# A change to a kernel

A Trainium2 kernel in raw Bass. Each change is traced through the code before it is run; then its result is given, and at the end why.

## The inputs

From the reference program:

~~~python
kernel_name = 'mk_conv_preact_d2_conv_nchw32_r4_a6f6dc'
_drawn_inputs = setup_inputs
def setup_inputs(seed: int=0):
    np.random.seed(seed)
    _w = jnp.asarray
    def _rec_inputs():
        import jax
        import jax.numpy as jnp
        _gk = jax.random.key(seed)
        x = -0.0003482 + 1 * jax.random.normal(jax.random.fold_in(_gk, 1), (16, 32, 48, 48), jnp.float32)
        return x
    x = _rec_inputs()
    def _L0_conv_setup():
        import jax, jax.numpy as jnp
        import numpy as np
        K = 9
        PAD = 4
        N_OUT, C_IN = (32, 32)
        def _gaussian_kernels(weight, k):
            sx, sy = (weight[..., 0], weight[..., 1])
            rad = weight[..., 2] / 180.0 * jnp.pi
            c, s = (jnp.cos(rad), jnp.sin(rad))
            sx2, sy2 = (sx * sx, sy * sy)
            a = c * c * sx2 + s * s * sy2
            b = c * s * (sx2 - sy2)
            d = s * s * sx2 + c * c * sy2
            det = a * d - b * b
            ia, ib, id_ = (d / det, -b / det, a / det)
            ax = jnp.arange(k, dtype=jnp.float32) - k // 2
            xx = ax[None, :]
            yy = ax[:, None]
            q = ia[..., None, None] * (xx * xx) + 2.0 * ib[..., None, None] * (xx * yy) + id_[..., None, None] * (yy * yy)
            ker = jnp.exp(-0.5 * q)
            return ker / jnp.sum(ker, axis=(-2, -1), keepdims=True)
        key = jax.random.key(seed)
        k1, k2, k3, k4, k5 = jax.random.split(key, 5)
        x = jax.random.normal(k1, (16, C_IN, 48, 48), jnp.float32)
        sx = jax.random.uniform(k2, (N_OUT, C_IN), jnp.float32, 0.2, 4.0)
        sy = jax.random.uniform(k3, (N_OUT, C_IN), jnp.float32, 0.2, 4.0)
        th = jax.random.uniform(k4, (N_OUT, C_IN), jnp.float32, 0.0, 2.0 * np.pi)
        weight = jnp.stack([sx, sy, th], axis=-1)
        bias = jax.random.normal(k5, (N_OUT,), jnp.float32) * 0.01
        return {'x': x, 'weight': weight, 'bias': bias}
    _L0_conv_all = _L0_conv_setup()
    _L0_conv_in = {k: v for k, v in _L0_conv_all.items() if k in ('weight', 'bias')}
    del _L0_conv_all
    def _L1_conv_setup():
        import jax, jax.numpy as jnp
        import numpy as np
        key = jax.random.key(seed)
        k1, k2 = jax.random.split(key)
        x = jax.random.normal(k1, (8, 32, 63, 63), dtype=jnp.float32)
        weight = jax.random.normal(k2, (32, 32, 5, 5), dtype=jnp.float32)
        return {'x': x, 'weight': weight}
    _L1_conv_all = _L1_conv_setup()
    _L1_conv_in = {k: v for k, v in _L1_conv_all.items() if k in ('weight',)}
    del _L1_conv_all
    return {'x': x, 'L0_conv_weight': _L0_conv_in['weight'], 'L0_conv_bias': _L0_conv_in['bias'], 'L1_conv_weight': _L1_conv_in['weight']}
def setup_inputs(seed=0):
    import zlib
    import numpy as np
    out = dict(_drawn_inputs(seed))
    spreads = {}
    factors = {'L0_conv_bias': 8.0}
    for name, (base, spread) in spreads.items():
        noise = np.random.default_rng([zlib.crc32(name.encode()), seed]).standard_normal(out[name].shape)
        drawn = base * np.exp(spread * noise) if base else spread * noise
        out[name] = jnp.asarray(drawn.astype(out[name].dtype))
    for name, factor in factors.items():
        out[name] = (out[name] * factor).astype(out[name].dtype)
    return out
~~~

## The kernel

This version passes the check below. Parts that the changes do not touch are left out, as marked.

~~~python
from contextlib import ExitStack
import numpy as np
import concourse.bass as bass
from concourse import mybir
ALU = mybir.AluOpType
ACT = mybir.ActivationFunctionType
AX_X = mybir.AxisListType.X
F32 = mybir.dt.float32
F16 = mybir.dt.float16
BF16 = mybir.dt.bfloat16
I32 = mybir.dt.int32
RMAX = bass.bass_isa.ReduceOp.max
P = 128
B, C, H, W = 16, 32, 48, 48
RB = P // C
T = H // RB
IMG = 2
# ... lines 18 to 21 left out
U = W // 3
OUTN = T * IMG * U
STREAMS = (1, 2, 0, 3, 4)
K1, K2 = 9, 5
PAD1 = 4
G1, G2 = 3, 2
KB1, KB2 = 3, 2
U1, U2 = U + G1 - 1, U + G2 - 1
W1 = 3 * (U1 - 1) + 5
# ... lines 31 to 42 stand in the diff
W2SRC = (5, 6, 0, 11, 0)
W2COUNT = (2, 4, 6, 8, 9)
SMALL = 10
XDMA, ZDMA = RB, 6
def table_constants():
    kr = np.arange(P)[:, None] // C
    e = np.arange(NE)[None, :]
    yy = (RB * (e // RB) - e % RB + kr - PAD1).astype(np.float32)
# ... lines 51 to 57 stand in the diff
            return ctx.enter_context(nc.sbuf_tensor(name, shape, dt))
        def sem(name):
            return ctx.enter_context(nc.semaphore(name))
        X = sb("X", [P, NP * PAIR])
        P1 = sb("P1", [P, R1, W1])
        Z = sb("Z", [P, R2, W])
# ... lines 64 to 68 left out
        wh = {1: sb("wh1", [P, 5, G1 * KB1 * P], F16), 2: sb("wh2", [P, 5, G2 * KB2 * P], F16)}
        wl = {1: sb("wl1", [P, 5, G1 * KB1 * P], F16), 2: sb("wl2", [P, 5, G2 * KB2 * P], F16)}
# ... lines 71 to 77 stand in the diff
        sums = {1: sb("sums1", [P, 4]), 2: sb("sums2", [P, 4])}
        mom = {1: sb("mom1", [P, 2, IMG]), 2: sb("mom2", [P, 2, IMG])}
        msq = {1: sb("msq1", [P, IMG]), 2: sb("msq2", [P, IMG])}
        var = {1: sb("var1", [P, IMG]), 2: sb("var2", [P, IMG])}
        vare = {1: sb("vare1", [P, IMG]), 2: sb("vare2", [P, IMG])}
        std = {1: sb("std1", [P, IMG]), 2: sb("std2", [P, IMG])}
# ... lines 84 to 92 stand in the diff
        rnd2 = sb("rnd2", [P, 2, C])
        frac = sb("frac", [P, 2, C])
# ... lines 95 to 98 left out
        bt = sb("bt", [P, NE, C])
        ca = pre[2][:, :, 0:NE * C]
        ak = sb("ak", [P, 4, C])
        arg = sb("arg", [P, K1, NE * C])
        ker = arg
        gt = sb("gt", [P, 5, G1 * NE * C])
# ... lines 105 to 111 stand in the diff
        wmax = sb("wmax", [P, 1])
        wall = sb("wall", [P, 1])
# ... lines 114 to 122 stand in the diff
        prm_loaded = sem("prm_loaded")
        bias_loaded = sem("bias_loaded")
        stage_loaded = sem("stage_loaded")
        z_loaded = sem("z_loaded")
        stored = sem("stored")
        pads_zero = sem("pads_zero")
        stage_zero = sem("stage_zero")
        consts_set = sem("consts_set")
        sums_done = {1: sem("sums1_done"), 2: sem("sums2_done")}
        stat_mm = {1: sem("stat1_mm"), 2: sem("stat2_mm")}
        small = {1: sem("small1"), 2: sem("small2")}
        std_done = {1: sem("std1_done"), 2: sem("std2_done")}
        norm_done = {1: sem("norm1_done"), 2: sem("norm2_done")}
        pre_done = {1: sem("pre1_done"), 2: sem("pre2_done")}
        s_done = {1: sem("s1_done"), 2: sem("s2_done")}
        hi_done = {1: sem("hi1_done"), 2: sem("hi2_done")}
        lo_done = {1: sem("lo1_done"), 2: sem("lo2_done")}
        conv_mm = {1: sem("conv1_mm"), 2: sem("conv2_mm")}
        m1_read = {1: sem("m1_read1"), 2: sem("m1_read2")}
        mid_done = {1: sem("mid1_done"), 2: sem("mid2_done")}
        res_done = {1: sem("res1_done"), 2: sem("res2_done")}
        out_done = {1: sem("out1_done"), 2: sem("out2_done")}
        dve_w = sem("dve_w")
        pool_w = sem("pool_w")
# ... lines 147 to 152 stand in the diff
        wmax_done = sem("wmax_done")
        def pair(n):
# ... lines 155 to 157 left out
        def cols(n, v):
            return pair(n).rearrange("p (r u v) -> p (r u) v", u=U, v=3)[:, :, v]
# ... lines 160 to 175 left out
                return tiles(s32, 1, 3, 1)
            return tiles(s32, c, j, j)
# ... lines 178 to 188 stand in the diff
                return
            eng.wait_ge(s, v)
        MARK = {}
        def pre_sum(nce, eng, c, n, i):
            j = PRESUM[i]
            a, b, op = ((1, 2, ALU.add), (1, 2, ALU.subtract), (0, 2, ALU.subtract), (4, 2, ALU.subtract))[i]
# ... lines 195 to 202 left out
        def _(sp):
            def rows(dram, n):
                return dram[bass.ds(n * IMG, IMG)].rearrange("m c (t k) x -> k c t m x", k=RB)
            def load(n):
                for k in range(RB):
                    dst = pair(n)[k * C:(k + 1) * C].rearrange("p (t m x) -> p t m x", t=T, m=IMG)
                    sp.dma_start(dst, rows(x, n)[k]).then_inc(x_loaded, 16)
            def store(n):
                sp.wait_ge(out_done[2], 5 * n + 5)
                for k in range(RB):
                    src = pair(n)[k * C:(k + 1) * C].rearrange("p (t m x) -> p t m x", t=T, m=IMG)
                    sp.dma_start(rows(out, n)[k], src).then_inc(stored, 16)
            def shift(n):
                RW = IMG * W
                zf = Z[:, :, :].rearrange("p r x -> p (r x)")
                src = pair(n)
                sp.wait_ge(out_done[1], 5 * n + 5)
                wait(sp, norm_done[2], n)
                sp.dma_start(zf[C:P, 0:PAIR], src[0:P - C, :]).then_inc(z_loaded, 16)
                sp.dma_start(zf[0:C, RW:RW + PAIR], src[P - C:P, :]).then_inc(z_loaded, 16)
                ends = ((0, 0, 1), (1, T, H - 2), (2, T, H - 3), (3, T, 2))
                for k, t, r in ends:
                    kr, tr = r % RB, r // RB
                    sp.dma_start(zf[k * C:(k + 1) * C, t * RW:(t + 1) * RW],
                                 src[kr * C:(kr + 1) * C, tr * RW:(tr + 1) * RW]).then_inc(z_loaded, 16)
# ... lines 228 to 232 left out
            for k in range(RB):
                sp.dma_start(stage[k * C:(k + 1) * C, :, k * K2:k * K2 + K2 * K2],
                             w1.rearrange("o c i j -> c o (i j)")).then_inc(stage_loaded, 16)
# ... lines 236 to 257 left out
            sp.wait_ge(stored, 16 * RB * NP)
        @block.vector
        def _(dve):
            count = [0]
            def done(ins):
                count[0] += 1
                ins.then_inc(dve_w, 1)
            def stage_end():
                dve.wait_ge(dve_w, count[0])
            tt, ts, stt = nc.vector.tensor_tensor, nc.vector.tensor_scalar, nc.vector.scalar_tensor_tensor
            def angles():
                dve.wait_ge(prm_loaded, 16 * RB)
# ... lines 270 to 278 left out
            def covariance():
                mul = ALU.mult
# ... lines 281 to 307 left out
            def exponents():
                mul = ALU.mult
                dve.wait_ge(tab_loaded, 16)
                def rows(v):
# ... lines 312 to 327 left out
                def next_exponent():
# ... lines 329 to 331 left out
                    if t is not None:
                        k = t - PAD1
                        done(stt(arg[:, t, :], btf, float(k), ca[:, abs(k) - 1, :], mul, ALU.add))
                        if t % 3 == 2:
                            MARK["exponents", t // 3] = count[0]
# ... lines 337 to 386 stand in the diff
                                             apply_absolute_value=True))
                MARK["largest2"] = count[0]
            def layer2_scale():
                dve.wait_ge(wmax_done, 1)
                done(ts(wclamp[:, :], wall[:, :], 1e-30, None, ALU.max))
                stage_end()
# ... lines 393 to 403 stand in the diff
                m = 0
# ... lines 405 to 415 stand in the diff
                wait(dve, norm_done[c], IMG * n)
                nc.vector.tensor_copy(mom[c][:, :, :].rearrange("p a b -> p (a b)"), STAT[c]).then_inc(small[c], 1)
                mean, ex2 = mom[c][:, 0, :], mom[c][:, 1, :]
                at = SMALL * n
                fill()
                dve.wait_ge(small[c], at + 1)
                stt(msq[c][:, :], mean, -1.0, mean, ALU.mult, ALU.mult).then_inc(small[c], 1)
                fill()
                dve.wait_ge(small[c], at + 2)
                tt(var[c][:, :], ex2, msq[c][:, :], ALU.add).then_inc(small[c], 1)
                fill()
                dve.wait_ge(small[c], at + 3)
                ts(vare[c][:, :], var[c][:, :], 0.0, EPS, ALU.max, ALU.add).then_inc(small[c], 1)
# ... lines 429 to 431 left out
                nc.vector.reciprocal(rcp[c][:, :], std[c][:, :]).then_inc(small[c], 1)
                fill()
                dve.wait_ge(small[c], at + 5)
                stt(msq[c][:, :], vare[c][:, :], 1.0 / (X_SCALE * X_SCALE), rcp[c][:, :], ALU.mult, ALU.mult).then_inc(small[c], 1)
                fill()
                dve.wait_ge(small[c], at + 6)
                tt(var[c][:, :], msq[c][:, :], rcp[c][:, :], ALU.mult).then_inc(small[c], 1)
                fill()
                dve.wait_ge(small[c], at + 7)
                ts(msq[c][:, :], var[c][:, :], -0.5, 1.5, ALU.mult, ALU.add).then_inc(small[c], 1)
                fill()
                dve.wait_ge(small[c], at + 8)
                tt(gsc[c][:, :], msq[c][:, :], rcp[c][:, :], ALU.mult).then_inc(small[c], 1)
                fill()
                dve.wait_ge(small[c], at + 9)
                stt(gof[c][:, :], mean, -1.0, gsc[c][:, :], ALU.mult, ALU.mult).then_inc(small[c], 1)
            def stream3(c, n):
                dve.wait_ge(norm_done[c], IMG * (n + 1))
                wait(dve, lo_done[c], 5 * n)
                tt(tiles(s32, c, 3, 3), dcol(c, 3, 3), dcol(c, 1, 3), ALU.subtract).then_inc(s_done[c], 1)
            def make_stream(c, n, i):
# ... lines 453 to 456 left out
                a, t_, dst = tiles(s32, c, 3, j), tiles(pre, c, i, j), tiles(s32, c, j, j)
                if j == 1:
                    tt(dst, a, t_, ALU.subtract).then_inc(s_done[c], 1)
                elif j == 2:
                    stt(dst, t_, 3.0, a, ALU.mult, ALU.add).then_inc(s_done[c], 1)
                elif j == 0:
                    stt(dst, t_, 2.0, a, ALU.mult, ALU.add).then_inc(s_done[c], 1)
                else:
                    stt(dst, a, -2.0, t_, ALU.mult, ALU.add).then_inc(s_done[c], 1)
            def low_half(c, n, k):
                j = STREAMS[k]
                dve.wait_ge(hi_done[c], 5 * n + k + 1)
                tt(half(lo, c, j), full(c, j), half(hi, c, j), ALU.subtract).then_inc(lo_done[c], 1)
# ... lines 470 to 518 stand in the diff
                make_stream(c, n, 0)
                make_stream(c, n, 1)
                low_half(c, n, 0)
                make_stream(c, n, 2)
                low_half(c, n, 1)
                make_stream(c, n, 3)
            def streams_alone(c, n):
# ... lines 526 to 531 left out
                own_stream(c, n, 3)
            def step(n, prep, ahead, first=False, last=False):
                if last:
                    streams_alone(2, n - 1)
                elif not first:
                    streams_ahead(2, n - 1)
# ... lines 538 to 549 stand in the diff
                if not last:
                    add_m0(1, n)
                if prep:
                    low_half(1, n + 1, 2)
                if not last:
                    add_m3(1, n)
                if prep:
                    low_half(1, n + 1, 3)
                if not last:
                    add_m4(1, n)
# ... lines 560 to 581 stand in the diff
                step(n, True, True)
            step(NP - 2, True, False)
            step(NP - 1, False, False)
            step(NP, False, False, last=True)
        @block.scalar
        def _(act):
            for k in range(2, RB):
                act.dma_start(prm[k * C:(k + 1) * C], w0.rearrange("o c j -> c o j")).then_inc(prm_loaded, 16)
            act.dma_start(tab[:, :], tables).then_inc(tab_loaded, 16)
            def channel_sums(c, n):
                if c == 1:
                    act.wait_ge(x_loaded, 16 * XDMA * (n + 1))
                else:
                    act.wait_ge(out_done[1], 5 * n + 5)
                wait(act, stat_mm[c], n)
                waste = junk[:, c - 1, :].rearrange("p (t x) -> p t x", t=T)
                for i in range(2 * IMG):
                    if i == 0:
                        wait(act, sums_done[c], 2 * IMG * n)
                        addressed(act)
                    else:
                        act.wait_ge(sums_done[c], 2 * IMG * n + i)
                        addressed(act)
                    nc.scalar.activation(waste, image(n, i % IMG), (ACT.Identity, ACT.Square)[i // IMG],
                                         accum_out=sums[c][:, i:i + 1]).then_inc(sums_done[c], 1)
            def standard_deviation(c, n):
                act.wait_ge(small[c], SMALL * n + 4)
                nc.scalar.activation(std[c][:, :], vare[c][:, :], ACT.Sqrt,
                                     scale=1.0 / (X_SCALE * X_SCALE)).then_inc(std_done[c], 1)
            def normalise1(n):
                act.wait_ge(small[1], SMALL * (n + 1))
                wait(act, s_done[1], 5 * n)
                wait(act, pre_done[1], 4 * n)
                act.wait_ge(pads_zero, 1)
                addressed(act)
                for i in range(IMG):
                    dst = P1[:, :, :].rearrange("p (t m) x -> p t m x", m=IMG)[:, :, i, PAD1:PAD1 + W]
                    nc.scalar.activation(dst, image(n, i), ACT.Identity, bias=gof[1][:, i:i + 1],
                                         scale=gsc[1][:, i:i + 1]).then_inc(norm_done[1], 1)
            def normalise2(n):
# ... lines 622 to 625 left out
                for i in range(IMG):
                    src = Z[:, :, :].rearrange("p (t m) x -> p t m x", m=IMG)[:, :, i, :]
                    dst = P2[:, :, :].rearrange("p (t m) x -> p t m x", m=IMG)[:, :, i, :]
                    for d0, d1, ds_, s0, s1, ss in ((1, 1 + W, 1, 0, W, 1), (0, W2, W2 - 1, 1, 3, 1),
                                                    (W + 1, W + 3, 1, W - 2, W - 4, -1)):
                        ins = nc.scalar.activation(dst[:, :, d0:d1:ds_], src[:, :, s0:s1:ss], ACT.Identity,
                                                   bias=gof[2][:, i:i + 1], scale=gsc[2][:, i:i + 1])
                    ins.then_inc(norm_done[2], 1)
            def high_half(c, n, k):
# ... lines 635 to 637 left out
                nc.scalar.copy(half(hi, c, j), full(c, j)).then_inc(hi_done[c], 1)
            def read_m1(c, n):
                act.wait_ge(conv_mm[c], 5 * n + 1)
                wait(act, mid_done[c], 2 * n)
                nc.scalar.activation(m1b[c][:, :], banks[:, BANK[c][0], 0:OUTN], ACT.Identity,
# ... lines 643 to 658 stand in the diff
            channel_sums(1, 0)
# ... lines 660 to 680 stand in the diff
                if not first:
                    normalise2(n - 1)
                if prep:
                    normalise1(n + 1)
                if not first:
# ... lines 686 to 689 left out
                if not first:
                    for k in range(2, 5):
                        high_half(2, n - 1, k)
                if ahead:
                    channel_sums(1, n + 2)
# ... lines 695 to 707 stand in the diff
                if prep:
                    standard_deviation(2, n)
            step(0, True, True, first=True)
# ... lines 711 to 715 left out
            step(NP, False, False, last=True)
        @block.gpsimd
# ... lines 718 to 725 stand in the diff
            def done(ins):
                count[0] += 1
                ins.then_inc(pool_w, 1)
# ... lines 729 to 735 stand in the diff
                done(ts(g2t[:, 7, :, :], tap2(1), 2.0, None, ALU.mult))
                stage_end()
                done(tt(g2t[:, 1, :, :], g2t[:, 0, :, :], tap2(1), ALU.add))
                done(tt(g2t[:, 3, :, :], tap2(1), g2t[:, 0, :, :], ALU.subtract))
                stage_end()
                done(tt(g2t[:, 5, :, :], g2t[:, 7, :, :], tap2(0), ALU.add))
                done(ts(g2t[:, 0, :, :], tap2(2), 4.0, None, ALU.mult))
                stage_end()
                done(tt(g2t[:, 7, :, :], g2t[:, 5, :, :], g2t[:, 0, :, :], ALU.add))
                stage_end()
                done(ts(g2t[:, 5, :, :], tap2(4), 2.0, None, ALU.mult))
                stage_end()
                done(tt(g2t[:, 6, :, :], g2t[:, 5, :, :], tap2(3), ALU.add))
                assert count[0] == W2SRC[3], count[0]
# ... lines 750 to 759 stand in the diff
                        pool.wait_ge(mid_done[c], 2 * n + 1)
                        if c == 1:
# ... lines 762 to 764 left out
                            pool.wait_ge(sums_done[2], 2 * IMG * (n + 1))
                    if i == 1:
# ... lines 767 to 775 stand in the diff
                if prep and not first:
# ... lines 777 to 786 stand in the diff
            step(1, True)
# ... lines 788 to 790 left out
            step(NP, False, last=True)
        @block.tensor
        def _(pe):
            KB = {1: KB1, 2: KB2}
            G = {1: G1, 2: G2}
            def stats(c, n):
                pe.wait_ge(sums_done[c], 2 * IMG * (n + 1))
                nc.tensor.matmul(STAT[c], group_t, sums[c][:, :], start=True, stop=True).then_inc(stat_mm[c], 1)
            def spans(c, j, g, b):
                if c == 2:
                    return (0, R1), (IMG * b, IMG * b + R1), (0, U)
                rows_out = ((IMG, R1), (0, R1), (0, R1 - IMG))[b]
                rows_in = ((0, R1 - IMG), (0, R1), (IMG, R1))[b]
# ... lines 804 to 826 stand in the diff
                        ins = nc.tensor.matmul(dst[:, o0:o1, u0:u1], wbuf[c][:, j, at:at + P],
                                               xbuf[c][:, j, i0:i1, g + u0:g + u1],
                                               start=(part == 0 and i == 0),
                                               stop=(part == 2 and i == len(steps) - 1))
                ins.then_inc(conv_mm[c], 1)
            def bank_free(c, n, k, final=False):
                if c == 1:
                    if k < 3:
                        wait(pe, out_done[2], 5 * (n - 2) + (1, 4, 5)[k])
                        if isinstance(n, int) and n == 1:
                            pe.wait_ge(*((m1_read[1], 1), (mid_done[1], 2), (out_done[1], 1))[k])
                    else:
                        wait(pe, out_done[1], 5 * (n - 1) + (4, 5)[k - 3])
                elif k == 0:
# ... lines 841 to 848 stand in the diff
                    pe.wait_ge(mid_done[1], 2 * (n + 2))
                else:
                    pe.wait_ge(out_done[1], 5 * (n + 1) + 1)
            def step(n, prep, ahead, first=False, last=False):
                if not last:
# ... lines 854 to 860 stand in the diff
                if not first:
                    for k in range(5):
                        if isinstance(n, int) and n == 1:
                            parts = W2COUNT[k]
# ... lines 865 to 878 stand in the diff
                step(n, True, True)
            step(NP - 2, True, False)
            step(NP - 1, False, False)
            step(NP, False, False, last=True)
def kernel(x, L0_conv_weight, L0_conv_bias, L1_conv_weight):
# ... lines 884 to 899 left out
~~~

## The check

Each version is built for the chip and then run in the instruction-level simulator with its race detector on. The run must end, and the outputs must be finite and agree with the reference within bounds. A version can fail by a data race, a semaphore race, a deadlock, NaN or inf, wrong values, a read of memory that it has not written, or a refusal by the build. The simulator fills memory that was never written with NaN and refuses most reads of bytes that still belong to an earlier tile. The race detector takes semaphore waits and drains, with what follows from them, as order. Queue order serves between TensorE's matmuls and transposes, except in the row-tile case below; on another engine it does not order a compute instruction's write after an earlier compute instruction's read, whatever the distance. It also counts as data races, when nothing orders them, two engines on one PSUM bank and 32-partition quadrant, reads included; two matmuls from different row tiles of one tiling mode into one bank and quadrant; and two Pool instructions in which different Q7 cores both read or both write the same 16 partitions, the cores being counted from each operand's start partition. A wait on an engine's compute instruction covers its earlier compute instructions. Most reads of SBUF or PSUM bytes last written under another tensor's name are refused, padding included.

## Change 1, to the kernel above

~~~diff
--- before.py
+++ after.py
@@ -31,12 +31,12 @@
 W2 = W + 4
 R1, R2 = T * IMG, (T + 1) * IMG
 X_SCALE = 64.0
-W1_SCALE = 4096.0
-W2_SCALE = 8192.0
-G_FACTOR = (0.5, -0.5, 1 / 6, 1 / 6, 1.0)
+W_SCALE = 4096.0
+OUT_FACTORS = (-1 / 2, 1 / 6, -1 / 6, 1 / 2, 1 / 6, 1 / 3, 2 / 3, 1.0)
 EPS = 1e-5
 ROUND = 12582912.0
 TWO_PI = 6.2831850
+NF = len(OUT_FACTORS)
 NE = KB1 * RB
 SPOS = {j: i + 1 for i, j in enumerate((3, 1, 2, 0, 4))}
 PRESUM = (1, 2, 0, 4)
@@ -51,7 +51,8 @@
     mask = np.where(np.abs(yy) <= PAD1, 0.0, -1e30).astype(np.float32)
     grp = (np.arange(P) % C) // (C // GROUPS)
     gm = (grp[:, None] == grp[None, :]).astype(np.float32) / np.float32(N_GROUP)
-    return np.concatenate([yy, yy * yy, mask, gm], axis=1).astype(np.float32)
+    fac = np.tile(np.array(OUT_FACTORS) / (X_SCALE * W_SCALE), (P, 1))
+    return np.concatenate([yy, yy * yy, mask, gm, fac], axis=1).astype(np.float32)
 def build(nc, x, w0, bias, w1, tables, out):
     with ExitStack() as ctx:
         def sb(name, shape, dt=F32):
@@ -71,7 +72,6 @@
         m1b = {1: sb("m1b1", [P, OUTN]), 2: sb("m1b2", [P, OUTN])}
         psum_ = {1: sb("ps1", [P, OUTN]), 2: sb("ps2", [P, OUTN])}
         pdif = {1: sb("pd1", [P, OUTN]), 2: sb("pd2", [P, OUTN])}
-        osc = {1: sb("osc1", [P, 4]), 2: sb("osc2", [P, 4])}
         bias_c = {1: sb("bias1", [P, 1]), 2: sb("bias2", [P, 1])}
         warm = sb("warm", [P, 1])
         junk = sb("junk", [P, 2, T * W], BF16)
@@ -84,9 +84,11 @@
         rcp = {1: sb("rcp1", [P, IMG]), 2: sb("rcp2", [P, IMG])}
         gsc = {1: sb("gsc1", [P, IMG]), 2: sb("gsc2", [P, IMG])}
         gof = {1: sb("gof1", [P, IMG]), 2: sb("gof2", [P, IMG])}
-        tab = sb("tab", [P, 3 * NE + P])
+        tab = sb("tab", [P, 3 * NE + P + NF])
         yy_t, yy2_t, mask_t = (tab[:, i * NE:(i + 1) * NE] for i in range(3))
         group_t = tab[:, 3 * NE:3 * NE + P]
+        factor_t = tab[:, 3 * NE + P:]
+        osc = {1: factor_t, 2: sb("osc2", [P, NF])}
         prm = sb("prm", [P, C, 3])
         turn = sb("turn", [P, 2, C])
         rnd = sb("rnd", [P, 2, C])
@@ -105,7 +107,7 @@
         ksg = sb("ksg", [P, G1, C])
         ksum = sb("ksum", [P, C])
         krec = sb("krec", [P, C])
-        rs = sb("rs", [P, 5, C])
+        rs = sb("rs", [P, C])
         NW2 = KB2 * RB
         stage = sb("stage", [P, C, NW2 * K2])
         g2t = sb("g2t", [P, 8, NW2, C])
@@ -114,9 +116,10 @@
         wclamp = sb("wclamp", [P, 1])
         wpow = sb("wpow", [P, 1], I32)
         winv = sb("winv", [P, 1], I32)
-        wsj = sb("wsj", [P, 4])
+        wsc = sb("wsc", [P, 1])
         banks = ctx.enter_context(nc.psum_tensor("banks", [P, 8, 512], F32))
         BANK = {1: (0, 1, 2, 3, 4), 2: (5, 6, 0, 1, 2)}
+        BANK_LAST = (5, 6, 0, 3, 4)
         STAT = {1: banks[:, 7, 0:4], 2: banks[:, 7, 4:8]}
         x_loaded = sem("x_loaded")
         tab_loaded = sem("tab_loaded")
@@ -147,6 +150,7 @@
         sin_done = sem("sin_done")
         exp_done = sem("exp_done")
         wh1_done = sem("wh1_done")
+        scaled04 = sem("scaled04")
         wl1_done = sem("wl1_done")
         wh2_done = sem("wh2_done")
         wl2_done = sem("wl2_done")
@@ -178,11 +182,17 @@
         def tap2(k):
             return stage[:, :, :].rearrange("p o (e j) -> p e o j", j=K2)[:, :, :, K2 - 1 - k]
         def W2PARTS(j):
-            return {0: ((0, tap2(0), 1), (1, tap2(3), 1)),
-                    1: ((0, g2t[:, 1, :, :], 2), (1, g2t[:, 2, :, :], 2)),
-                    2: ((0, g2t[:, 3, :, :], 3), (1, g2t[:, 4, :, :], 3)),
-                    3: ((0, g2t[:, 7, :, :], 3), (1, g2t[:, 6, :, :], 3)),
-                    4: ((0, tap2(2), 0),)}[j]
+            return {0: ((0, tap2(0)), (1, tap2(3))),
+                    1: ((0, g2t[:, 1, :, :]), (1, g2t[:, 2, :, :])),
+                    2: ((0, g2t[:, 3, :, :]), (1, g2t[:, 4, :, :])),
+                    3: ((0, g2t[:, 7, :, :]), (1, g2t[:, 6, :, :])),
+                    4: ((0, tap2(2)),)}[j]
+        def tap(k):
+            return ker[:, :, :].rearrange("p (g k) e -> p g k e", k=3)[:, :, k, :]
+        def gtv(i):
+            return gt[:, i, :].rearrange("p (g e) -> p g e", g=G1)
+        def per_output(v, rows):
+            return v[:, :].unsqueeze(1).to_broadcast([P, rows, C])
         block = ctx.enter_context(nc.Block())
         def wait(eng, s, v):
             if isinstance(v, int) and v <= 0:
@@ -337,50 +347,44 @@
                 small_stats(1, 0, fill=next_exponent)
                 for _ in range(K1):
                     next_exponent()
-            def tap(k):
-                return ker[:, :, :].rearrange("p (g k) e -> p g k e", k=3)[:, :, k, :]
-            def gtv(i):
-                return gt[:, i, :].rearrange("p (g e) -> p g e", g=G1)
-            def kernel_sums():
+            def kernel_group(g):
+                dve.wait_ge(exp_done, g + 1)
+                done(tt(gtv(0)[:, g], tap(0)[:, g], tap(2)[:, g], ALU.add))
+                stage_end()
+                done(tt(gtv(1)[:, g], gtv(0)[:, g], tap(1)[:, g], ALU.add))
+                stage_end()
+                done(nc.vector.tensor_reduce(ksg[:, g, :], gtv(1)[:, g].rearrange("p (r o) -> p o r", o=C), AX_X, ALU.add))
+                stage_end()
+                if g > 0:
+                    done(tt(ksum[:, :], ksg[:, 0, :] if g == 1 else ksum[:, :], ksg[:, g, :], ALU.add))
+            def kernel_scale():
+                stage_end()
+                done(nc.vector.reciprocal(krec[:, :], ksum[:, :]))
+                stage_end()
+                done(ts(rs[:, :], krec[:, :], W_SCALE, None, ALU.mult))
+                stage_end()
+                MARK["rs"] = count[0]
+            def scale_stream1():
                 for g in range(G1):
-                    dve.wait_ge(exp_done, g + 1)
-                    done(tt(gtv(0)[:, g], tap(0)[:, g], tap(2)[:, g], ALU.add))
-                    stage_end()
-                    done(tt(gtv(1)[:, g], gtv(0)[:, g], tap(1)[:, g], ALU.add))
-                    stage_end()
-                    done(nc.vector.tensor_reduce(ksg[:, g, :], gtv(1)[:, g].rearrange("p (r o) -> p o r", o=C), AX_X, ALU.add))
-                stage_end()
-                done(tt(ksg[:, 0, :], ksg[:, 0, :], ksg[:, 1, :], ALU.add))
-                stage_end()
-                done(tt(ksum[:, :], ksg[:, 0, :], ksg[:, 2, :], ALU.add))
-                stage_end()
-                done(nc.vector.reciprocal(krec[:, :], ksum[:, :]))
-                stage_end()
-                for j in STREAMS:
-                    done(ts(rs[:, j, :], krec[:, :], W1_SCALE * G_FACTOR[j], None, ALU.mult))
-                stage_end()
-            def kernel_stream(k):
-                mul = ALU.mult
-                j = STREAMS[k]
-                if j == 2:
-                    done(tt(gtv(2), tap(1), gtv(0), ALU.subtract))
-                    stage_end()
-                if j == 3:
-                    done(stt(gtv(4), tap(1), 2.0, tap(0), mul, ALU.add))
-                    stage_end()
-                    done(stt(gtv(3), tap(2), 4.0, gtv(4), mul, ALU.add))
-                    stage_end()
-                src = {0: tap(0), 4: tap(2)}.get(j)
-                if src is None:
-                    done(tt(gt[:, j, :].rearrange("p (r o) -> p r o", o=C),
-                            gt[:, j, :].rearrange("p (r o) -> p r o", o=C),
-                            rs[:, j, :].unsqueeze(1).to_broadcast([P, G1 * NE, C]), mul))
-                else:
-                    for g in range(G1):
-                        done(tt(gt[:, j, g * NE * C:(g + 1) * NE * C].rearrange("p (e o) -> p e o", o=C),
-                                src[:, g, :].rearrange("p (e o) -> p e o", o=C),
-                                rs[:, j, :].unsqueeze(1).to_broadcast([P, NE, C]), mul))
-                MARK["scaled", k] = count[0]
+                    src = gtv(1)[:, g].rearrange("p (r o) -> p r o", o=C)
+                    done(tt(src, src, per_output(rs, NE), ALU.mult))
+                    MARK["stream1", g] = count[0]
+            def scale_stream(j):
+                src = gt[:, j, :].rearrange("p (r o) -> p r o", o=C)
+                done(tt(src, src, per_output(rs, G1 * NE), ALU.mult))
+                MARK["stream", j] = count[0]
+            def kernel_stream2():
+                done(tt(gtv(2), tap(1), gtv(0), ALU.subtract))
+                stage_end()
+                MARK["free", 0] = count[0]
+                scale_stream(2)
+            def kernel_stream3():
+                done(stt(gtv(4), tap(1), 2.0, tap(0), ALU.mult, ALU.add))
+                stage_end()
+                done(stt(gtv(3), tap(2), 4.0, gtv(4), ALU.mult, ALU.add))
+                stage_end()
+                MARK["free", 4] = count[0]
+                scale_stream(3)
             def layer2_largest():
                 dve.wait_ge(stage_loaded, 16 * RB)
                 done(nc.vector.tensor_reduce(wmax[:, :], stage[:, :, :].rearrange("p o e -> p (o e)"), AX_X, ALU.max,
@@ -393,11 +397,9 @@
                 done(ts(wpow[:, :], wclamp[:, :].bitcast(I32), 0x7F800000, None, ALU.bitwise_and))
                 stage_end()
                 done(ts(winv[:, :], wpow[:, :], -1.0, float(0x7F000000), ALU.mult, ALU.add))
-                for f, v in enumerate((1.0, -1.0, 2.0, 4.0)):
-                    done(ts(osc[2][:, f:f + 1], wpow[:, :].bitcast(F32), v / (X_SCALE * W2_SCALE), None, ALU.mult))
-                stage_end()
-                for f, v in enumerate((1.0, 0.5, -0.5, 1 / 6)):
-                    done(ts(wsj[:, f:f + 1], winv[:, :].bitcast(F32), v * W2_SCALE, None, ALU.mult))
+                done(ts(osc[2][:, :], factor_t, wpow[:, :].bitcast(F32), None, ALU.mult))
+                stage_end()
+                done(ts(wsc[:, :], winv[:, :].bitcast(F32), W_SCALE, None, ALU.mult))
                 stage_end()
                 MARK["scale2"] = count[0]
             def low_layer2():
@@ -405,11 +407,11 @@
                 for k in range(5):
                     j = STREAMS[k]
                     dve.wait_ge(pool_w, W2SRC[k])
-                    for g, src, f in W2PARTS(j):
+                    for g, src in W2PARTS(j):
                         m += 1
                         dve.wait_ge(wh2_done, m)
                         sl = slice(g * NW2 * C, (g + 1) * NW2 * C)
-                        stt(wl[2][:, j, sl].rearrange("p (e o) -> p e o", o=C), src, wsj[:, f:f + 1],
+                        stt(wl[2][:, j, sl].rearrange("p (e o) -> p e o", o=C), src, wsc[:, 0:1],
                             wh[2][:, j, sl].rearrange("p (e o) -> p e o", o=C), ALU.mult, ALU.subtract).then_inc(wl2_done, 1)
             def small_stats(c, n, fill=lambda: None):
                 dve.wait_ge(stat_mm[c], n + 1)
@@ -470,49 +472,51 @@
             def own_stream(c, n, i):
                 pre_sum(nc.vector, dve, c, n, i)
                 make_stream(c, n, i)
-            def product(c, k):
-                return banks[:, BANK[c][k], 0:OUTN]
+            def product(c, k, last=False):
+                return banks[:, BANK_LAST[k] if last else BANK[c][k], 0:OUTN]
             def middle(c, n):
                 dve.wait_ge(conv_mm[c], 5 * n + 2)
                 dve.wait_ge(m1_read[c], n + 1)
                 wait(dve, res_done[c], 3 * n)
-                stt(psum_[c][:, :], product(c, 1), osc[c][:, 0:1], m1b[c][:, :], ALU.mult, ALU.add).then_inc(mid_done[c], 1)
-                stt(pdif[c][:, :], product(c, 1), osc[c][:, 1:2], m1b[c][:, :], ALU.mult, ALU.add).then_inc(mid_done[c], 1)
+                stt(psum_[c][:, :], product(c, 1), osc[c][:, 1:2], m1b[c][:, :], ALU.mult, ALU.add).then_inc(mid_done[c], 1)
+                stt(pdif[c][:, :], product(c, 1), osc[c][:, 2:3], m1b[c][:, :], ALU.mult, ALU.add).then_inc(mid_done[c], 1)
             def add_m0(c, n):
                 dve.wait_ge(conv_mm[c], 5 * n + 3)
                 dve.wait_ge(res_done[c], 3 * n + 1)
-                stt(cols(n, 0), product(c, 2), osc[c][:, 0:1], cols(n, 0), ALU.mult, ALU.add).then_inc(out_done[c], 1)
-            def add_m3(c, n):
+                stt(cols(n, 0), product(c, 2), osc[c][:, 3:4], cols(n, 0), ALU.mult, ALU.add).then_inc(out_done[c], 1)
+            def add_m3(c, n, last=False):
                 dve.wait_ge(conv_mm[c], 5 * n + 4)
                 dve.wait_ge(res_done[c], 3 * n + 3)
-                stt(cols(n, 1), product(c, 3), osc[c][:, 2:3], cols(n, 1), ALU.mult, ALU.add).then_inc(out_done[c], 1)
-                stt(cols(n, 2), product(c, 3), osc[c][:, 3:4], cols(n, 2), ALU.mult, ALU.add).then_inc(out_done[c], 1)
+                stt(cols(n, 1), product(c, 3, last), osc[c][:, 5:6], cols(n, 1), ALU.mult, ALU.add).then_inc(out_done[c], 1)
+                stt(cols(n, 2), product(c, 3, last), osc[c][:, 6:7], cols(n, 2), ALU.mult, ALU.add).then_inc(out_done[c], 1)
                 dve.wait_ge(out_done[c], 5 * n + 1)
-                stt(cols(n, 0), product(c, 3), osc[c][:, 0:1], cols(n, 0), ALU.mult, ALU.add).then_inc(out_done[c], 1)
-            def add_m4(c, n):
+                stt(cols(n, 0), product(c, 3, last), osc[c][:, 4:5], cols(n, 0), ALU.mult, ALU.add).then_inc(out_done[c], 1)
+            def add_m4(c, n, last=False):
                 dve.wait_ge(conv_mm[c], 5 * n + 5)
                 dve.wait_ge(out_done[c], 5 * n + 3)
-                stt(cols(n, 2), product(c, 4), osc[c][:, 0:1], cols(n, 2), ALU.mult, ALU.add).then_inc(out_done[c], 1)
+                stt(cols(n, 2), product(c, 4, last), osc[c][:, 7:8], cols(n, 2), ALU.mult, ALU.add).then_inc(out_done[c], 1)
             angles()
             covariance()
             exponents()
+            kernel_group(0)
             stream3(1, 0)
             own_stream(1, 0, 0)
-            kernel_sums()
-            kernel_stream(0)
+            kernel_group(1)
+            kernel_group(2)
+            kernel_scale()
+            scale_stream1()
             low_half(1, 0, 0)
-            kernel_stream(1)
+            kernel_stream2()
             own_stream(1, 0, 1)
             own_stream(1, 0, 2)
             low_half(1, 0, 1)
-            kernel_stream(2)
+            kernel_stream3()
             low_half(1, 0, 2)
-            kernel_stream(3)
+            own_stream(1, 0, 3)
             low_half(1, 0, 3)
-            own_stream(1, 0, 3)
-            kernel_stream(4)
+            low_half(1, 0, 4)
+            layer2_largest()
             small_stats(1, 1)
-            low_half(1, 0, 4)
             dve.wait_ge(consts_set, 1)
             def streams_ahead(c, n):
                 stream3(c, n)
@@ -538,12 +542,10 @@
                 if not first:
                     for k in range(2, 5):
                         low_half(2, n - 1, k)
-                if last:
-                    add_m3(2, n - 2)
-                    add_m4(2, n - 2)
                 if not last:
                     middle(1, n)
                 if first:
+                    layer2_scale()
                     streams_alone(1, 1)
                 elif prep:
                     streams_ahead(1, n + 1)
@@ -560,22 +562,24 @@
                 if prep:
                     low_half(1, n + 1, 4)
                 if first:
-                    layer2_largest()
-                    layer2_scale()
                     low_layer2()
                 if not last and not prep:
                     small_stats(2, n)
                 if not first:
                     middle(2, n - 1)
+                if last:
+                    add_m3(2, n - 2)
+                    add_m4(2, n - 2)
+                if not first:
                     add_m0(2, n - 1)
+                if not first and (prep or last):
+                    add_m3(2, n - 1, last)
+                    add_m4(2, n - 1, last)
                 if ahead:
                     dve.wait_ge(stat_mm[2], n + 1)
                     small_stats(1, n + 2)
                 if prep:
                     small_stats(2, n)
-                if not first and (prep or last):
-                    add_m3(2, n - 1)
-                    add_m4(2, n - 1)
             step(0, True, True, first=True)
             step(1, True, True)
             with dve.Fori(2, NP - 2) as n:
@@ -643,16 +647,25 @@
                                      bias=bias_c[c][:, 0:1], scale=osc[c][:, 0:1]).then_inc(m1_read[c], 1)
             def high_kernel(k):
                 j = STREAMS[k]
-                act.wait_ge(dve_w, MARK["scaled", k])
+                if k == 0:
+                    for g in range(G1):
+                        act.wait_ge(dve_w, MARK["stream1", g])
+                        at = slice(g * NE * C, (g + 1) * NE * C)
+                        nc.scalar.copy(wh[1][:, j, at], gt[:, j, at]).then_inc(wh1_done, 1)
+                    return
+                if j in (0, 4):
+                    act.wait_ge(scaled04, 1 if j == 0 else 2)
+                else:
+                    act.wait_ge(dve_w, MARK["stream", j])
                 nc.scalar.copy(wh[1][:, j, :], gt[:, j, :]).then_inc(wh1_done, 1)
             def high_layer2():
                 for k in range(5):
                     j = STREAMS[k]
                     act.wait_ge(pool_w, W2SRC[k])
                     act.wait_ge(dve_w, MARK["scale2"])
-                    for g, src, f in W2PARTS(j):
+                    for g, src in W2PARTS(j):
                         ins = nc.scalar.mul(wh[2][:, j, g * NW2 * C:(g + 1) * NW2 * C].rearrange("p (e o) -> p e o", o=C),
-                                            src, wsj[:, f:f + 1])
+                                            src, wsc[:, 0:1])
                         ins.then_inc(wh2_done, 1)
             act.wait_ge(dve_w, MARK["angle"])
             nc.scalar.activation(sc[:, :, :], frac[:, :, :], ACT.Sin, scale=TWO_PI).then_inc(sin_done, 1)
@@ -660,21 +673,22 @@
             standard_deviation(1, 0)
             act.wait_ge(consts_set, 1)
             nc.scalar.activation(warm[:, :], bias_c[2][:, :], ACT.Exp)
-            normalise1(0)
-            for g in range(3):
+            for g in range(G1):
                 act.wait_ge(dve_w, MARK["exponents", g])
                 nc.scalar.activation(ker[:, 3 * g:3 * g + 3, :], arg[:, 3 * g:3 * g + 3, :], ACT.Exp).then_inc(exp_done, 1)
+                if g == 0:
+                    normalise1(0)
             high_half(1, 0, 0)
-            channel_sums(1, 1)
             high_kernel(0)
             high_kernel(1)
             high_half(1, 0, 1)
+            high_kernel(2)
             high_half(1, 0, 2)
-            high_kernel(2)
             high_half(1, 0, 3)
+            channel_sums(1, 1)
             high_kernel(3)
+            high_kernel(4)
             high_half(1, 0, 4)
-            high_kernel(4)
             standard_deviation(1, 1)
             act.wait_ge(bias_loaded, 16 * RB)
             def step(n, prep, ahead, first=False, last=False):
@@ -695,13 +709,15 @@
                 if prep:
                     for k in range(5):
                         high_half(1, n + 1, k)
+                if first:
+                    high_layer2()
+                if not first and prep:
+                    read_m1(2, n - 1)
                 if not last:
                     channel_sums(2, n)
                 if not last and not prep:
                     standard_deviation(2, n)
-                if first:
-                    high_layer2()
-                if not first:
+                if not first and not prep:
                     read_m1(2, n - 1)
                 if ahead:
                     standard_deviation(1, n + 2)
@@ -718,8 +734,6 @@
         def _(pool):
             nc.gpsimd.memset(stage[:, :, :], 0.0).then_inc(stage_zero, 1)
             nc.gpsimd.memset(P1[:, :, :], 0.0).then_inc(pads_zero, 1)
-            for f, v in enumerate((1.0, -1.0, 2.0, 4.0)):
-                nc.gpsimd.memset(osc[1][:, f:f + 1], v / (X_SCALE * W1_SCALE))
             nc.gpsimd.memset(bias_c[2][:, :], 0.0).then_inc(consts_set, 1)
             tt, ts = nc.gpsimd.tensor_tensor, nc.gpsimd.tensor_scalar
             count = [0]
@@ -729,7 +743,7 @@
             def stage_end():
                 pool.wait_ge(pool_w, count[0])
             def layer2_taps():
-                marks = [0] * 5
+                pool.wait_ge(stage_loaded, 16 * RB)
                 done(tt(g2t[:, 0, :, :], tap2(0), tap2(2), ALU.add))
                 done(tt(g2t[:, 2, :, :], tap2(3), tap2(4), ALU.add))
                 done(tt(g2t[:, 4, :, :], tap2(4), tap2(3), ALU.subtract))
@@ -750,10 +764,20 @@
             def pre_sums(c, n):
                 for i in range(4):
                     pre_sum(nc.gpsimd, pool, c, n, i)
+            def scale_taps(j):
+                pool.wait_ge(dve_w, max(MARK["rs"], MARK["free", j]))
+                for g in range(G1):
+                    src = tap(0 if j == 0 else 2)[:, g, :].rearrange("p (e o) -> p e o", o=C)
+                    ins = tt(gtv(j)[:, g, :].rearrange("p (e o) -> p e o", o=C), src, per_output(rs, NE), ALU.mult)
+                ins.then_inc(scaled04, 1)
             def low_kernel(k):
                 j = STREAMS[k]
-                pool.wait_ge(wh1_done, k + 1)
-                tt(wl[1][:, j, :], gt[:, j, :], wh[1][:, j, :], ALU.subtract).then_inc(wl1_done, 1)
+                for g in range(G1 if k == 0 else 1):
+                    at = slice(g * NE * C, (g + 1) * NE * C) if k == 0 else slice(0, G1 * NE * C)
+                    pool.wait_ge(wh1_done, g + 1 if k == 0 else G1 + k)
+                    if j in (0, 4):
+                        pool.wait_ge(scaled04, 1 if j == 0 else 2)
+                    tt(wl[1][:, j, at], gt[:, j, at], wh[1][:, j, at], ALU.subtract).then_inc(wl1_done, 1)
             def residual(c, n):
                 for i, (v, src) in enumerate(((0, psum_), (1, pdif), (2, psum_))):
                     if i == 0:
@@ -767,9 +791,17 @@
                         pool.wait_ge(mid_done[c], 2 * n + 2)
                     addressed(pool)
                     tt(cols(n, v), cols(n, v), src[c][:, :], ALU.add).then_inc(res_done[c], 1)
+            layer2_taps()
             pool.wait_ge(pads_zero, 1)
-            for k in range(5):
-                low_kernel(k)
+            low_kernel(0)
+            scale_taps(0)
+            low_kernel(1)
+            low_kernel(2)
+            scale_taps(4)
+            low_kernel(3)
+            low_kernel(4)
+            pool.wait_ge(dve_w, MARK["largest2"])
+            nc.gpsimd.partition_all_reduce(wall[:, :], wmax[:, :], P, RMAX).then_inc(wmax_done, 1)
             def step(n, prep, first=False, last=False):
                 if not first and not last:
                     pre_sums(2, n - 1)
@@ -777,10 +809,6 @@
                     pre_sums(1, n + 1)
                 if not last:
                     residual(1, n)
-                if first:
-                    pool.wait_ge(dve_w, MARK["largest2"])
-                    nc.gpsimd.partition_all_reduce(wall[:, :], wmax[:, :], P, RMAX).then_inc(wmax_done, 1)
-                    layer2_taps()
                 if not first:
                     residual(2, n - 1)
             step(0, True, first=True)
@@ -804,23 +832,25 @@
                 u0 = 1 if g == 0 and j != 4 else 0
                 u1 = U - 1 if g == G1 - 1 and j != 0 else U
                 return rows_out, rows_in, (u0, u1)
-            def conv_stream(c, n, k, first=False):
+            def conv_stream(c, n, k, first=False, final=False):
                 j = STREAMS[k]
                 groups = 1 if (c == 2 and j == 4) else G[c]
                 steps = [(g, b) for g in range(groups) for b in range(KB[c])]
                 steps.sort(key=lambda gb: gb != ((1, 1) if c == 1 else (0, 0)))
-                dst = banks[:, BANK[c][k], 0:OUTN].rearrange("p (r u) -> p r u", u=U)
+                dst = banks[:, (BANK_LAST if final else BANK[c])[k], 0:OUTN].rearrange("p (r u) -> p r u", u=U)
                 parts = ((wh, hi), (wh, lo), (wl, hi))
                 for part, (wbuf, xbuf) in enumerate(parts):
                     if part == 0:
                         pe.wait_ge(hi_done[c], 5 * n + k + 1)
                         if first:
-                            pe.wait_ge(wh1_done, k + 1)
+                            pe.wait_ge(wh1_done, 2 if k == 0 else G1 + k)
                     if part == 1:
                         pe.wait_ge(lo_done[c], 5 * n + k + 1)
                     if part == 2 and first:
-                        pe.wait_ge(wl1_done, k + 1)
+                        pe.wait_ge(wl1_done, G1 + k)
                     for i, (g, b) in enumerate(steps):
+                        if first and k == 0 and part == 0 and i == len(steps) - KB1:
+                            pe.wait_ge(wh1_done, G1)
                         block_at = b if c == 1 else KB2 - 1 - b
                         at = (g * KB[c] + block_at) * P
                         (o0, o1), (i0, i1), (u0, u1) = spans(c, j, g, b)
@@ -841,8 +871,10 @@
                     wait(pe, m1_read[2], n)
                 elif k == 1:
                     wait(pe, mid_done[2], 2 * n)
+                elif final and k == 2:
+                    pe.wait_ge(out_done[2], 5 * (n - 1) + 1)
                 elif final:
-                    pe.wait_ge(out_done[2], 5 * (n - 1) + (1, 4, 5)[k - 2])
+                    pe.wait_ge(out_done[1], 5 * n + k + 1)
                 elif k == 2:
                     pe.wait_ge(m1_read[1], n + 2)
                 elif k == 3:
@@ -854,7 +886,9 @@
                     for k in range(5):
                         bank_free(1, n, k)
                         conv_stream(1, n, k, first)
-                        if k == 0 and isinstance(n, int) and n == 1:
+                        if k == 1 and first:
+                            stats(1, 1)
+                        if k == 1 and isinstance(n, int) and n == 1:
                             stats(2, 0)
                     if first:
                         stats(1, n + 2)
@@ -865,14 +899,13 @@
                             pe.wait_ge(wh2_done, parts)
                             pe.wait_ge(wl2_done, parts)
                         bank_free(2, n - 1, k, final=last)
-                        conv_stream(2, n - 1, k)
-                        if k == 2 and ahead:
+                        conv_stream(2, n - 1, k, final=last)
+                        if k == 4 and ahead:
                             stats(1, n + 2)
-                        if not last and k == (2 if prep else 1):
+                        if not last and k == (4 if prep else 1):
                             stats(2, n)
             pe.wait_ge(tab_loaded, 16)
             stats(1, 0)
-            stats(1, 1)
             step(0, True, True, first=True)
             step(1, True, True)
             with pe.Fori(2, NP - 2) as n:
~~~

### Trace

1. Hunks in order.
   - Constants: one W_SCALE, OUT_FACTORS (8), NF.
   - Table: 8 extra columns.
   - osc[1] becomes a view of `tab`, osc[2] is [P,8], rs shrinks to [P,C], wsj becomes wsc.
   - BANK_LAST and semaphore scaled04 are new; W2PARTS loses its factor.
   - DVE: kernel_group, kernel_scale, scale_stream and streams 2 and 3 replace kernel_sums and kernel_stream.
   - DVE layer-2 scale, low_layer2, output factor columns and start order change; add_m3 and add_m4 of layer 2 move.
   - ACT: high_kernel in groups, new start order, read_m1(2) and high_layer2 earlier.
   - Pool: layer2_taps first, scale_taps, grouped low_kernel, all-reduce before step 0.
   - PE: wh1/wl1 counts, the final bank map, stats moved.

2. Factors. Old m1 weight factor -0.5 with osc 1 becomes osc[:,0] = -1/2. m2 took 1/6 times ±1, now columns 1 and 2. m0 is 1/2 in column 3. m3 took 1/6 times 1, 2, 4, now columns 4 (1/6), 5 (1/3), 6 (2/3). m4 is column 7. All agree, and `fac` divides by X_SCALE*W_SCALE.

3. Does fp16 overflow? In layer 2, winv = 1/wpow, so each tap times winv is below 2. The largest sum is 4+2+1 = 7 taps: 7*2*4096 = 57344, below 65504. In layer 1 taps are nonnegative with sum 1, so at most 4*4096 = 16384. No inf.

4. Who writes osc[1]? The table DMA. DVE waits `tab_loaded` in exponents. ACT's read_m1 waits conv_mm, which PE raises after `pe.wait_ge(tab_loaded, 16)`. osc[2] is written by DVE before wl2_done, PE waits that, and ACT waits conv_mm[2]. Scalars are fp32 [P,1].

5. Kernel sums. g=0 waits exp_done 1; each reduction is followed by stage_end. At g=1 ksum = ksg0+ksg1; at g=2 ksum+ksg2, with stage_ends between. kernel_scale starts with stage_end. scale_stream1 works in place on gtv(1) after every reduction has completed.

6. Can Pool overwrite gt[0] while DVE reads it? Its last reader is `tt(gtv(2), tap(1), gtv(0))`. "free",0 is marked after the following stage_end, and scale_taps(0) waits that count. gt[4] is last read by the gtv(3) op, and "free",4 follows its stage_end. `rs` is covered by the max. The exp results are covered because DVE waited exp_done 3 first. No race here.

7. Counts. ACT raises wh1_done to 3 for k=0, then 4,5,6,7. Pool waits 1,2,3 and then 3+k = 4..7. wl1_done has the same counts, and PE waits 3+k. For k=0, PE begins at wh1_done 2: the sorted steps are (1,1), three of g=0, (1,0), (1,2), and then i=6 begins g=2. len-KB1 = 9-3 = 6 waits for 3. Group slices are 384 = KB1*P wide. These agree.

8. scaled04 is raised by the last of three Pool instructions, and a wait on it covers the earlier two. ACT waits 1 for j=0 (k=2) and 2 for j=4 (k=4). Pool itself waits before its own read.

9. Does the start-up deadlock? ACT does exp 0, normalise1(0), exps 1 and 2, high_half 0. DVE does group 0, stream3, own_stream 0, groups 1 and 2, scales. ACT's high_kernel(2) needs Pool's scale_taps(0), which needs low_kernel(0) and free 0; DVE reaches that after low_half 0, with hi_done 1 already posted. ACT's high_kernel(4) needs scale_taps(4), after low_kernel(2) at wh1_done 5. DVE reaches free 4 before its low_half 2. DVE's low_half 4 waits hi_done 5 only after own_stream 3 has been issued. No cycle.

10. stats(1,1) now follows conv_stream(1,0,1). That needs hi/lo 2, wh1/wl1 4 and sums_done 8, none of which waits for small_stats(1,1). ACT's channel_sums(1,1) comes after normalise1(0), which waited small[1] 10, so DVE's earlier bank 7 read is ordered before the PE write. stats(1,2) needs sums after normalise1(1), hence small 20.

11. layer2_taps begins Pool's work with stage_loaded 64, so the stage bytes are ordered. The SP lines before the stage loads are partly left out; the printed ones show no wait on later Pool work. Pool counts still give 5, 6, 11 for W2SRC. The all-reduce waits largest2, which DVE now reaches before step 0, and DVE waits wmax_done after middle(1,0). ACT's high_layer2 waits scale2 only, before low_layer2.

12. Step 0 on DVE waits stat_mm[2] 1. PE posts it after conv(1,1,1), which needs m1_read 1, mid_done 2 and hi/lo 7. Those come earlier in DVE's step 0. channel_sums(2,0) needs out_done[1] 5, also earlier. No cycle.

13. Middle trip n=3. DVE does middle, m0, m3, m4 of (2,2), then waits stat_mm[2] 4. PE does conv(2,2,0..4), stats(1,5), stats(2,3), so no conv waits for a statistic. ACT's read_m1(2,2) precedes channel_sums(2,3) and needs only conv_mm 11. Could bank 7 be written by PE while DVE reads it? DVE reads after stat_mm[2] 4, when both stats of the trip are done. The next write, stats(1,6), needs sums issued after normalise2(3), whose completed prerequisites include both small_stats chains if it keeps the wait on small[2]; that wait is in left-out, unchanged lines. The statistics order printed in DVE puts small_stats(1,5) before small_stats(2,3).

14. Last trips, NP=8. Step 7 uses `k == 1` for stats(2,7), and DVE runs small_stats(2,7) before middle(2,6). (2,6) m3/m4 are deferred, with banks 1 and 2 still live. Step 8 writes banks 5,6,0,3,4. Bank 5 waits m1_read[2] 7; bank 6 waits mid_done[2] 14; bank 0 waits out_done[2] 31, the m0(2,6) read; banks 3 and 4 wait out_done[1] 39 and 40, the third m3(1,7) and the m4(1,7) reads. DVE reads banks 1 and 2 for (2,6) while PE never writes them again. middle(2,7) before m3(2,6) needs conv_mm 37 and res_done 21, neither depending on m3(2,6). add_m3 and add_m4 read with last=True, and add_m0 uses bank 0 in both maps.

15. Moving own_stream(1,0,3) before low_half(1,0,3): it writes s32 slot 4 and reads slot 3, which low_half also only reads. Nothing is overwritten.

16. The likeliest fault would have been Pool's write of gt[0] against DVE's read, or the last pair's bank reuse. The first closes on `max(MARK["rs"], MARK["free", j])`, the second on `pe.wait_ge(out_done[1], 5 * n + k + 1)`. The riskiest is that reuse of banks 3 and 4, and its counts fit. The forecast is a pass, with the left-out SP and normalise2 lines as the remaining doubt.

Verdict before the run: it passes the check (chance of passing: 83 in 100).

### Result

The version passed the check.

## Why change 1 passed

A near version was refused by the build:

~~~text
ValueError: I-1862: Engine Pool is invalid for TensorScalarPtr instruction. Must be DVE. A scalar_tensor_tensor runs only on the Vector engine (DVE), and the compiler refuses the program. Use nc.vector.scalar_tensor_tensor
  line 904, in kernel: build(nc, *args, out)
  line 719, in build: @block.gpsimd
  line 776, in _: low_kernel(k)
  line 759, in low_kernel: stt(low, W1SRC(j)[:, g], W_SCALE, high, ALU.mult, ALU.subtract).then_inc(wl1_done, 1)
~~~

From that version to this one (the hunks that bear on the fault; 11 others are left out):

~~~diff
--- before.py
+++ after.py
@@ -354,25 +353,37 @@
                 stage_end()
                 done(tt(gtv(1)[:, g], gtv(0)[:, g], tap(1)[:, g], ALU.add))
-                MARK["stream1", g] = count[0]
+                stage_end()
+                done(nc.vector.tensor_reduce(ksg[:, g, :], gtv(1)[:, g].rearrange("p (r o) -> p o r", o=C), AX_X, ALU.add))
+                stage_end()
+                if g > 0:
+                    done(tt(ksum[:, :], ksg[:, 0, :] if g == 1 else ksum[:, :], ksg[:, g, :], ALU.add))
+            def kernel_scale():
+                stage_end()
+                done(nc.vector.reciprocal(krec[:, :], ksum[:, :]))
+                stage_end()
+                done(ts(rs[:, :], krec[:, :], W_SCALE, None, ALU.mult))
+                stage_end()
+                MARK["rs"] = count[0]
+            def scale_stream1():
+                for g in range(G1):
+                    src = gtv(1)[:, g].rearrange("p (r o) -> p r o", o=C)
+                    done(tt(src, src, per_output(rs, NE), ALU.mult))
+                    MARK["stream1", g] = count[0]
+            def scale_stream(j):
+                src = gt[:, j, :].rearrange("p (r o) -> p r o", o=C)
+                done(tt(src, src, per_output(rs, G1 * NE), ALU.mult))
+                MARK["stream", j] = count[0]
             def kernel_stream2():
                 done(tt(gtv(2), tap(1), gtv(0), ALU.subtract))
-                MARK["kernel", 2] = count[0]
+                stage_end()
+                MARK["free", 0] = count[0]
+                scale_stream(2)
             def kernel_stream3():
                 done(stt(gtv(4), tap(1), 2.0, tap(0), ALU.mult, ALU.add))
                 stage_end()
                 done(stt(gtv(3), tap(2), 4.0, gtv(4), ALU.mult, ALU.add))
-                MARK["kernel", 3] = count[0]
-            def output_scale1():
-                done(nc.vector.tensor_reduce(ksum[:, :], gt[:, 1, :].rearrange("p (r o) -> p o r", o=C), AX_X, ALU.add))
-                stage_end()
-                done(tt(kown[:, :], ksum[:, :], own_t, ALU.mult))
-                stage_end()
-                done(nc.vector.tensor_reduce(kcol[:, :], kown[:, :], AX_X, ALU.add))
-                stage_end()
-                done(nc.vector.reciprocal(krec[:, :], kcol[:, :]))
-                stage_end()
-                done(ts(osc[1][:, :], factor_t, krec[:, 0:1], None, ALU.mult))
-                MARK["osc1"] = count[0]
-                stage_end()
+                stage_end()
+                MARK["free", 4] = count[0]
+                scale_stream(3)
             def layer2_largest():
                 dve.wait_ge(stage_loaded, 16 * RB)
@@ -722,5 +736,5 @@
             nc.gpsimd.memset(P1[:, :, :], 0.0).then_inc(pads_zero, 1)
             nc.gpsimd.memset(bias_c[2][:, :], 0.0).then_inc(consts_set, 1)
-            tt, ts, stt = nc.gpsimd.tensor_tensor, nc.gpsimd.tensor_scalar, nc.gpsimd.scalar_tensor_tensor
+            tt, ts = nc.gpsimd.tensor_tensor, nc.gpsimd.tensor_scalar
             count = [0]
             def done(ins):
@@ -751,11 +765,18 @@
                 for i in range(4):
                     pre_sum(nc.gpsimd, pool, c, n, i)
+            def scale_taps(j):
+                pool.wait_ge(dve_w, max(MARK["rs"], MARK["free", j]))
+                for g in range(G1):
+                    src = tap(0 if j == 0 else 2)[:, g, :].rearrange("p (e o) -> p e o", o=C)
+                    ins = tt(gtv(j)[:, g, :].rearrange("p (e o) -> p e o", o=C), src, per_output(rs, NE), ALU.mult)
+                ins.then_inc(scaled04, 1)
             def low_kernel(k):
                 j = STREAMS[k]
-                for g in (range(G1) if k == 0 else [slice(0, G1)]):
+                for g in range(G1 if k == 0 else 1):
+                    at = slice(g * NE * C, (g + 1) * NE * C) if k == 0 else slice(0, G1 * NE * C)
                     pool.wait_ge(wh1_done, g + 1 if k == 0 else G1 + k)
-                    high = wh[1][:, j, :].rearrange("p (g e) -> p g e", g=G1)[:, g]
-                    low = wl[1][:, j, :].rearrange("p (g e) -> p g e", g=G1)[:, g]
-                    stt(low, W1SRC(j)[:, g], W_SCALE, high, ALU.mult, ALU.subtract).then_inc(wl1_done, 1)
+                    if j in (0, 4):
+                        pool.wait_ge(scaled04, 1 if j == 0 else 2)
+                    tt(wl[1][:, j, at], gt[:, j, at], wh[1][:, j, at], ALU.subtract).then_inc(wl1_done, 1)
             def residual(c, n):
                 for i, (v, src) in enumerate(((0, psum_), (1, pdif), (2, psum_))):
~~~

The easiest break was `low_kernel` on Pool. The residue fp16 needs is scaled kernel minus high half, and fusing the scale into it takes a `scalar_tensor_tensor`. The near version issued that as `stt(low, W1SRC(j)[:, g], W_SCALE, high, ALU.mult, ALU.subtract)` on `nc.gpsimd`. The build stopped with "Engine Pool is invalid for TensorScalarPtr instruction. Must be DVE". That rule comes from the message; it is about the engine, so no semaphore could help.

The passing version keeps every `stt` on `nc.vector`. The scale is applied earlier, by `scale_stream1` and `scale_stream` on DVE and by `scale_taps` on Pool. Pool then needs only `tt(wl[1][:, j, at], gt[:, j, at], wh[1][:, j, at], ALU.subtract)`, with `tt, ts = nc.gpsimd.tensor_tensor, nc.gpsimd.tensor_scalar`.

The split adds a write of `gt` by Pool over slots DVE has read. `pool.wait_ge(dve_w, max(MARK["rs"], MARK["free", j]))` orders it: `MARK["free", 0]` and `MARK["free", 4]` are each taken after the `stage_end()` that follows the last read. `scaled04` then orders the readers of those two slots. Dropping these waits was not run.

On a chip. No chip run of this version is shown, and a pass in the simulator leaves that open.

The trace in hindsight. The forecast was right. Steps 6 and 8 close the new `gt` writes, and step 14 closes the last pair's bank reuse. No step tests whether each Pool instruction is legal on Pool, which is what the near version failed on.

Two steps are false. Step 11: "ACT's high_layer2 waits scale2 only"; it also waits `pool_w` at `W2SRC[k]`. Step 13: read_m1(2,2) "needs only conv_mm 11"; it also waits `mid_done[2]` 4.

Step 13 leans on left-out `normalise2` lines, step 11 on left-out SP lines, and step 15 on left-out helper lines. The pass settles those doubts for the simulator only.

To carry over. When a change moves a fused scale-and-subtract between engines, check that the instruction is allowed on that engine: `scalar_tensor_tensor` is DVE only, while the plain `tensor_tensor` built here on Pool. If the fusion is split, check the waits on the buffer that the separate scaling overwrites.
